# A change to a kernel

A Trainium2 kernel in raw Bass. Each change is traced through the code before it is run; then its result is given, and at the end why.

## The inputs

From the reference program:

~~~python
kernel_name = 'mk_conv_attn_hybrid_d2_conv_nhwc1024_r4_87fbb2'
~~~

The reference program's inputs, by name, type and shape:

~~~text
x: float32 [1, 32, 32, 256]
L0_conv_gate_w: float32 [256, 8]
L0_conv_w1: float32 [8, 256, 1024]
L0_conv_w3: float32 [8, 256, 1024]
L0_conv_w2: float32 [8, 1024, 256]
L1_attn_Wqkv: float32 [256, 768]
L1_attn_bqkv: float32 [768]
L1_attn_Wo: float32 [256, 256]
L1_attn_bo: float32 [256]
L1_ffn_router_w: float32 [8, 256]
L1_ffn_w1: float32 [256, 4096]
L1_ffn_w2: float32 [4096, 256]
~~~

## The kernel

This version passes the check below. Parts that the changes do not touch are left out, as marked.

~~~python
from contextlib import ExitStack
import concourse.bass as bass
from concourse import mybir
F32 = mybir.dt.float32
F32R = mybir.dt.float32r
F16 = mybir.dt.float16
I32 = mybir.dt.int32
U32 = mybir.dt.uint32
BF16 = mybir.dt.bfloat16
ALU = mybir.AluOpType
ACT = mybir.ActivationFunctionType
AX_X = mybir.AxisListType.X
P = 128
T = 1024
C = 256
KC = C // P
TT = T // P
HALF = 512
NH = T // HALF
E = 8
GROUP = 8
HEADS = 16
D = C // HEADS
HG = 4
GROUPS = HEADS // HG
QT = HALF // P
MASKED = -1e30
NT = 3
NB = NT * P
ROW = C + E
GN_EPS = LN_EPS = 1e-5
class Moe:
    def __init__(self, name, f, gated, nb):
        self.name, self.gated = name, gated
        self.nb = nb
        self.blocks = -(-T // nb)
        self.further = self.blocks - 1
        self.tiles = [(t, min(P, nb - t * P)) for t in range(-(-nb // P))]
        self.nf = f // P
        self.ups = KC * (2 if gated else 1)
        self.per_chunk = self.nf // 2
        self.cols = self.ups * P + C
        self.staged = 16 * (3 if gated else 2)
        self.bring_at = self.nf // 2 - 1
STEPS = [(qb, kt) for qb in range(NH) for kt in range(QT * (qb + 1))]
NSTEPS = len(STEPS)
def attention_order():
    def rows_of(g):
        pieces = []
        for pr in range(2):
            pieces += [("rows", g, 2 * pr + j, i, c) for j in range(2) for i in range(TT)
                       for c in range(1 + (i >= QT))]
            pieces.append(("maxcol", g, pr))
        at = pieces.index(("rows", g, 2, 3, 0)) + 1
        return pieces[:at] + [("maxrow", g, 0, th) for th in range(NH)] + pieces[at:]
    order = [("proj", qk, mt, th) for mt in range(KC) for qk in range(2) for th in range(NH)]
    values = [("v", tt) for tt in range(TT)]
    order += values[0:QT]
    for n, piece in enumerate(rows_of(0)):
        order.append(piece)
        if n % 4 == 3 and n // 4 + QT < TT:
            order.append(values[n // 4 + QT])
    for g in range(GROUPS):
        more = g + 1 < GROUPS
        rows = rows_of(g + 1) if more else []
        first = 3 if g else 0
        per = len(rows) / (HG * (NSTEPS - first))
        owed = 0.0
        for s in range(NSTEPS):
            for j in range(HG):
                order.append(("cols", g, s, j))
                if s == 0 and j == 1:
                    order += [("maxrow", g, 1, th) for th in range(NH)]
                if s >= first:
                    owed += per
                    while owed > 0.5 and rows:
                        order.append(rows.pop(0))
                        owed -= 1
                if j == 1 and s:
                    order.append(("values", g, s - 1))
                    if s - 1 == QT - 1:
                        order.append(("take", g, 0))
            if s == 1 and g:
                order.append(("out", g - 1, 1))
            if s == QT + 1:
                order.append(("out", g, 0))
            if not more and s == QT + 2:
                order += [("turn", 0, k) for k in range(KC)]
            if not more and s in (QT + 3, QT + 4):
                order += [("wo", 2 * (s - QT - 3)), ("wo", 2 * (s - QT - 3) + 1)]
        order += rows
        order += [("values", g, NSTEPS - 1), ("take", g, 1)]
    order += [("out", GROUPS - 1, 1)] + [("turn", 1, k) for k in range(KC)] + [("wo", tt) for tt in range(QT, TT)]
    return order
ORDER = attention_order()
BY_VECTOR = {piece: n for n, piece in enumerate(p for p in ORDER if p[0] in ("v", "rows", "maxrow", "out", "turn", "wo"))}
BY_SCALAR = {piece: n for n, piece in enumerate(p for p in ORDER if p[0] == "cols")}
PROJS = {piece: n for n, piece in enumerate(p for p in ORDER if p[0] == "proj")}
TURN_BANKS = 3
STACK_Q, STACK_K = ("hi", "hi", "lo"), ("hi", "lo", "hi")
STACKED = 3 * D
MAX_ROW = 2 * STACKED
STACK_DMAS = 2 * 2 * 3
def build(nc, x_d, xT_d, gate_d, w1_d, w3_d, w2_d, wqkv_d, bqkv_d, wo_d, bo_d, router_d, v1_d, v2_d, rows0_d, res0_d, rows1_d, res1_d):
    L0 = Moe("l0", w1_d.shape[2], True, 5 * P // 2)
    L1 = Moe("l1", v1_d.shape[1] // E, False, 3 * P)
    def at(name, shape, dt, offset):
        return nc.alloc_sbuf_tensor_at(name, shape, dt, offset=offset)
    cursor = [16512]
    def place(name, shape, dt, size=4):
        offset = cursor[0]
        n = size
        for s in shape[1:]:
            n *= s
        cursor[0] += (n + 31) // 32 * 32
        return at(name, shape, dt, offset), offset
    w_hi, WHI = place("w_hi", [P, L0.nf, 768], F32R)
    w_lo, WLO = place("w_lo", [P, L0.nf, 768], F32R)
    stage0, STG = place("stage0", [P, 2, L0.per_chunk * L0.cols], F32)
    xT, XT = place("xT", [P, KC, T], F32)
    xnT, XNT = place("xnT", [P, KC, T], F32)
    rows, _ = place("rows", [P, TT, ROW], F32)
    tok, _ = place("tok", [P, TT, C], F32)
    got, EXP = place("got", [P, 2, NT, ROW], F32)
    xg_hi, XG = place("xg_hi", [P, 2, KC, NB], F32R)
    xg_lo, _ = place("xg_lo", [P, 2, KC, NB], F32R)
    hot, _ = place("hot", [P, TT, NB], F16, 2)
    sil, _ = place("sil", [P, 2, NB], F32)
    prod, _ = place("prod", [P, 2, NB], F32)
    a_hi, _ = place("a_hi", [P, 2, NB], F32R)
    a_lo, _ = place("a_lo", [P, 2, NB], F32R)
    gated_y, _ = place("gated_y", [P, 2, NT, C], F32)
    got_o, _ = place("got_o", [P, NT, ROW], F32)
    xo_hi, _ = place("xo_hi", [P, KC, NB], F32R)
    xo_lo, _ = place("xo_lo", [P, KC, NB], F32R)
    hot_o, _ = place("hot_o", [P, TT, NB], F16, 2)
    gated_o, EXP_END = place("gated_o", [P, NT, C], F32)
    ident, _ = place("ident", [P, P], F32)
    identb, _ = place("identb", [P, P], BF16, 2)
    mask_q, _ = place("mask_q", [P, P], BF16, 2)
    mask_k, _ = place("mask_k", [P, P], BF16, 2)
    group_mat, _ = place("group_mat", [P, P], F32)
    before, _ = place("before", [P, P], BF16, 2)
    ones, _ = place("ones", [P, P], BF16, 2)
    n_places = max(m.blocks * m.nb for m in (L0, L1))
    places, _ = place("places", [P, n_places], F16, 2)
    token_of, _ = place("token_of", [P, TT, 2], F16, 2)
    spare_row, _ = place("spare_row", [P, NT], F32)
    sel, _ = place("sel", [P, TT, E], BF16, 2)
    pos, _ = place("pos", [P, TT, E + 1], F32)
    gate_of, _ = place("gate_of", [P, 2, NT], F32)
    count, _ = place("count", [P, E], I32)
    extra, _ = place("extra", [P, E], F32)
    extra2, _ = place("extra2", [P, E], F32)
    earlier, _ = place("earlier", [P, E, E], F32)
    extra_of, _ = place("extra_of", [P, E, E], F32)
    ran_before, _ = place("ran_before", [P, E], I32)
    found, _ = place("found", [P, 2, NT, 2], F32)
    found_o, _ = place("found_o", [P, NT, 2], F32)
    from_row, _ = place("from_row", [P, 2, NT], U32)
    to_row, _ = place("to_row", [P, 2, NT], U32)
    from_row_o, _ = place("from_row_o", [P, NT], U32)
    to_row_o, _ = place("to_row_o", [P, NT], U32)
    missing, _ = place("missing", [P, 2, NT], F32)
    gate_w, _ = place("gate_w", [P, KC, E], F32)
    router_w, _ = place("router_w", [P, KC, E], F32)
    stats, _ = place("stats", [P, KC, NH, 6], F32)
    small, _ = place("small", [P, 32], F32)
    tok_stats, _ = place("tok_stats", [P, TT, 6], F32)
    tok_mv, _ = place("tok_mv", [P, TT, 2], F32)
    std, _ = place("std", [P, TT], F32)
    rstd, _ = place("rstd", [P, TT], F32)
    rt, _ = place("rt", [P, 10, TT, E], F32)
    rs, _ = place("rs", [P, 10, TT], F32)
    order, _ = place("order", [P, TT, E], F32)
    eps, _ = place("eps", [P, 1], F32)
    bqk, _ = place("bqk", [P, 2, KC], F32)
    bv, _ = place("bv", [P, C], F32)
    key_ones, _ = place("key_ones", [P, 2], F32)
    v_sb, _ = place("v_sb", [P, TT, HEADS, 2 * D], F32)
    probs, PROBS = place("probs", [P, 2 * HG, HALF], F32)
    assert cursor[0] <= nc.sbuf_usable_end
    x_hi = at("x_hi", [P, KC, T], F32R, XT)
    x_lo = at("x_lo", [P, KC, T], F32R, XNT)
    stage1 = at("stage1", [P, 2, L1.per_chunk * L1.cols], F32, STG)
    q_st = at("q_st", [P, 2, 2, T], F32R, WHI)
    k_st = at("k_st", [P, 2, 2, 2, T], F32R, WHI + 16384)
    att = at("att", [P, KC, T], F32, XNT)
    att_tok = at("att_tok", [P, TT, C], F32, XT)
    bo = at("bo", [P, C], F32, STG + 20480)
    wo_sb = at("wo_sb", [P, KC, C], F32, STG + 21504)
    max_t = at("max_t", [P, 2, TT, P], F32, STG + 8192)
    taken = at("taken", [P, 2, HALF], F32, STG + 16384)
    qk_hi = at("qk_hi", [P, 2, KC, T], F32R, EXP)
    qk_lo = at("qk_lo", [P, 2, KC, T], F32R, EXP + 16384)
    wqkv_hi = at("wqkv_hi", [P, KC, 3 * C], F32R, EXP + 32768)
    wqkv_lo = at("wqkv_lo", [P, KC, 3 * C], F32R, EXP + 38912)
    rsum = at("rsum", [P, QT, HG], F32, EXP + 53248)
    maxes = at("maxes", [P, 2, HG, TT, 2], F32, EXP + 57344)
    assert EXP + 57856 <= EXP_END + NT * C * 4
    wqkv = at("wqkv", [P, KC, 3 * C], F32, PROBS)
    ctx = ExitStack()
    banks = ctx.enter_context(nc.psum_tensor("banks", [P, 8 * HALF], F32))
    bank = [banks[:, i * HALF:(i + 1) * HALF] for i in range(8)]
    def sem(name):
        return ctx.enter_context(nc.semaphore(name))
    x_in, gatew_in, routerw_in, attn_in, wo_in = (sem(n) for n in (
        "x_in", "gatew_in", "routerw_in", "attn_in", "wo_in"))
    tok_in = [sem(f"tok{th}_in") for th in range(NH)]
    pool_step, dve_step, dma_go = sem("pool_step"), sem("dve_step"), sem("dma_go")
    act_left, dve_left = sem("act_left"), sem("dve_left")
    ident_ready, blank_ready = sem("ident_ready"), sem("blank_ready")
    group_ready, spare_ready, consts_ready, cleared = (
        sem("group_ready"), sem("spare_ready"), sem("consts_ready"), sem("cleared"))
    gn_stats, gn_mean, gn_var, gn_std = sem("gn_stats"), sem("gn_mean"), sem("gn_var"), sem("gn_std")
    normed, xnT_ready, turned, rows_copied = sem("normed"), sem("xnT_ready"), sem("turned"), sem("rows_copied")
    ln_stats, ln_var, ln_std = sem("ln_stats"), sem("ln_var"), sem("ln_std")
    turned_hi, turned_lo = sem("turned_hi"), sem("turned_lo")
    logits_done, logits_centred, logits_exp = sem("logits_done"), sem("logits_centred"), sem("logits_exp")
    rows_ready, sel_ready, ranked, counts_ready, ran_ready = (
        sem("rows_ready"), sem("sel_ready"), sem("ranked"), sem("counts_ready"), sem("ran_ready"))
    moe_sems = {}
    for m in (L0, L1):
        moe_sems[m.name] = {n: sem(f"{m.name}_{n}") for n in (
            "res_in", "rows_out", "staged0", "staged1", "whi_done", "wlo_done",
            "hot_ready", "found", "from_ready", "missing", "to_ready", "gates", "gathered0", "gathered1", "xt", "xhi", "xlo",
            "up_done", "sil_done", "up_free", "a_hi_done", "a_ready", "a_free", "y_done", "gy_ready",
            "added", "all_added", "gy_free")}
        moe_sems[m.name].update({"o_" + n: sem(f"{m.name}_o_{n}") for n in (
            "hot_ready", "found", "from_ready", "missing", "to_ready", "gathered", "xt", "xhi", "xlo",
            "up_done", "sil_done", "prod_done", "a_hi_done", "a_ready", "a_free", "gy_ready", "added")})
    wqkv_hi_done, wqkv_lo_done = sem("wqkv_hi_done"), sem("wqkv_lo_done")
    proj_mm, proj_hi, proj_free = sem("proj_mm"), sem("proj_hi"), sem("proj_free")
    stacked = [[sem(f"stacked{par}{pr}") for pr in range(2)] for par in range(2)]
    key_rows, k_zeros = sem("key_rows"), sem("k_zeros")
    to_vector, by_vector = sem("to_vector"), sem("by_vector")
    to_scalar, by_scalar = sem("to_scalar"), sem("by_scalar")
    maxcol_ready, pv_done, taken_out, biased = sem("maxcol_ready"), sem("pv_done"), sem("taken_out"), sem("biased")
    def staging(m, b):
        st = (stage0 if m.gated else stage1)[:, b, :]
        n = m.ups * m.per_chunk * P
        return (st[:, 0:n].rearrange("p (u f) -> p u f", u=m.ups),
                st[:, n:n + m.per_chunk * C].rearrange("p (f c) -> p f c", c=C))
    def load_stage(eng, m, e, b):
        s = moe_sems[m.name][f"staged{b}"]
        w = m.per_chunk * P
        ups, downs = staging(m, b)
        if m.gated:
            for i, src in enumerate((w1_d, w3_d)):
                eng.dma_start(ups[:, KC * i:KC * (i + 1), :],
                              src[bass.ds(e, 1), :, b * w:(b + 1) * w].rearrange("a (k p) f -> p (a k) f", p=P)
                              ).then_inc(s, 16)
            eng.dma_start(downs, w2_d[bass.ds(e, 1), b * w:(b + 1) * w, :].rearrange(
                "a (f p) c -> p (a f) c", p=P)).then_inc(s, 16)
        else:
            eng.dma_start(ups, v1_d.rearrange("(k p) f -> p k f", p=P)[:, :, bass.ds(e * (m.nf * P) + b * w, w)]
                          ).then_inc(s, 16)
            eng.dma_start(downs, v2_d[bass.ds(e * (m.nf * P) + b * w, w), :].rearrange("(f p) c -> p f c", p=P)
                          ).then_inc(s, 16)
    def slot_parts(m, f, buf):
        ups, downs = staging(m, f // m.per_chunk)
        i = f % m.per_chunk
        n = m.ups * P
        return ((buf[:, f, 0:n].rearrange("p (u c) -> p u c", c=P), ups[:, :, i * P:(i + 1) * P]),
                (buf[:, f, n:n + C], downs[:, i, :]))
    def branch(eng, e, m, work):
        tokens = eng.value_load(count[0:1, bass.ds(e, 1)], min_val=0, max_val=T)
        def from_block(b, first):
            with eng.If(tokens > b * m.nb):
                if b == 1:
                    first = eng.value_load(ran_before[0:1, bass.ds(e, 1)], min_val=0, max_val=E * m.further)
                work(b, first + (b - 1))
                if b + 1 < m.blocks:
                    from_block(b + 1, first)
        from_block(1, None)
    block = ctx.enter_context(nc.Block())
    @block.sync
    def _(sp):
        s0, s1 = moe_sems["l0"], moe_sems["l1"]
        for k in range(KC):
            sp.dma_start(xT[:, k, :], xT_d[k * P:(k + 1) * P, :]).then_inc(x_in, 16)
        sp.dma_start(gate_w[:, :, :], gate_d.rearrange("(k p) e -> p k e", p=P)).then_inc(gatew_in, 16)
        load_stage(sp, L0, 0, 0)
        sp.dma_start(res0_d[0:T, :], x_d).then_inc(s0["res_in"], 16)
        load_stage(sp, L0, 0, 1)
        sp.wait_ge(spare_ready, 1)
        for d, s in ((res0_d, s0), (res1_d, s1)):
            sp.dma_start(d[T:T + NB, :].rearrange("(t p) c -> p t c", p=P), gated_o[:, :, :]
                         ).then_inc(s["res_in"], 16)
        sp.dma_start(router_w[:, :, :], router_d.rearrange("(k p) e -> p k e", p=P)).then_inc(routerw_in, 16)
        for i in range(2):
            for k in range(KC):
                lo = i * C + k * P
                sp.dma_start(bqk[:, i, k:k + 1], bqkv_d[lo:lo + P].rearrange("(p a) -> p a", a=1)
                             ).then_inc(attn_in, 16)
        sp.dma_start(bv[:, :], bqkv_d[2 * C:3 * C].partition_broadcast(P)).then_inc(attn_in, 16)
        sp.dma_start(wqkv[:, :, :], wqkv_d.rearrange("(k p) n -> p k n", p=P)).then_inc(attn_in, 16)
        def store_rows(m, rows_d):
            sp.wait_ge(rows_ready, 1 + (not m.gated))
            sp.wait_ge(rows_copied, TT // 2)
            sp.dma_start(rows_d.rearrange("(t p) c -> p t c", p=P), rows[:, :, :]
                         ).then_inc(moe_sems[m.name]["rows_out"], 16)
        store_rows(L0, rows0_d)
        with sp.Fori(1, E) as e:
            for b in range(2):
                sp.wait_ge(s0["wlo_done"], (e - 1) * L0.nf + (b + 1) * L0.per_chunk)
                load_stage(sp, L0, e, b)
        sp.wait_ge(s0["wlo_done"], E * L0.nf)
        for b in range(2):
            load_stage(sp, L1, 0, b)
        sp.wait_ge(s0["added"], 16 * NT * E)
        sp.wait_ge(s0["all_added"], 1)
        for th in range(NH):
            sp.dma_start(tok[:, QT * th:QT * (th + 1), :],
                         res0_d[th * HALF:(th + 1) * HALF, :].rearrange("(t p) c -> p t c", p=P)
                         ).then_inc(tok_in[th], 16)
        sp.wait_ge(s0["gy_ready"], E + 1)
        sp.dma_start(wo_sb[:, :, :], wo_d.rearrange("(k p) c -> p k c", p=P)).then_inc(wo_in, 16)
        sp.dma_start(bo[:, :], bo_d.partition_broadcast(P)).then_inc(wo_in, 16)
        sp.wait_ge(cleared, 1)
        sp.wait_ge(k_zeros, 1)
        for g in range(GROUPS):
            if g < 2:
                sp.wait_ge(proj_free, 2 * NH)
            else:
                sp.wait_ge(proj_free, len(PROJS))
                sp.wait_ge(by_scalar, BY_SCALAR["cols", g - 2, NSTEPS - 1, HG - 1] + 1)
            for pr in range(2):
                mt, a = (2 * g + pr) // QT, (2 * g + pr) % QT
                for h in range(2):
                    src = slice(2 * D * a + D * h, 2 * D * a + D * (h + 1))
                    for c in range(3):
                        dst = slice(STACKED * h + D * c, STACKED * h + D * (c + 1))
                        for qk, part, to in ((0, STACK_Q[c], q_st[dst, g % 2, pr, :]),
                                             (1, STACK_K[c], k_st[dst, g % 2, pr, h, :])):
                            sp.dma_start(to.bitcast(F32), (qk_hi if part == "hi" else qk_lo)[src, qk, mt, :].bitcast(F32)
                                         ).then_inc(stacked[g % 2][pr], 16)
        sp.wait_ge(by_vector, len(BY_VECTOR))
        sp.dma_start(res1_d[0:T, :].rearrange("(t p) c -> p t c", p=P), tok[:, :, :]).then_inc(s1["res_in"], 16)
        store_rows(L1, rows1_d)
        with sp.Fori(1, E) as e:
            for b in range(2):
                sp.wait_ge(s1["wlo_done"], (e - 1) * L1.nf + (b + 1) * L1.per_chunk)
                load_stage(sp, L1, e, b)
        sp.wait_ge(s1["added"], 16 * NT * E)
        sp.wait_ge(s1["all_added"], 1)
    @block.gpsimd
    def _(pool):
        n = [0]
        def link(ins):
            n[0] += 1
            ins.then_inc(pool_step, 1)
            pool.wait_ge(pool_step, n[0])
        for m in (L0, L1):
            pool.sem_inc(moe_sems[m.name]["gy_free"], 2)
        link(pool.memset(group_mat[:, :], 1.0 / GROUP))
        grouped = group_mat[:, :].rearrange("p (g c) -> p g c", c=GROUP)
        link(pool.affine_select(out=grouped, in_=grouped, compare_op=ALU.is_ge, fill=0.0, base=0,
                                pattern=[[-GROUP, P // GROUP], [0, GROUP]], channel_multiplier=1))
        link(pool.affine_select(out=grouped, in_=grouped, compare_op=ALU.is_ge, fill=0.0, base=GROUP - 1,
                                pattern=[[GROUP, P // GROUP], [0, GROUP]], channel_multiplier=-1))
        pool.memset(eps[:, :], GN_EPS).then_inc(group_ready, 1)
        pool.memset(gated_o[:, :, :], 0.0).then_inc(spare_ready, 1)
        pool.memset(hot[:, :, L0.nb:NB], 0.0)
        pool.memset(hot_o[:, :, L0.nb:NB], 0.0)
        pool.memset(gated_y[:, :, NT - 1, :], 0.0).then_inc(blank_ready, 1)
        link(pool.memset(ident[:, :], 0.0))
        link(pool.affine_select(out=ident[:, :], in_=ident[:, :], compare_op=ALU.not_equal, fill=1.0, base=0,
                                pattern=[[-1, P]], channel_multiplier=1))
        pool.sem_inc(ident_ready, 1)
        link(pool.memset(ones[:, :], 1.0))
        link(pool.affine_select(out=before[:, :], in_=ones[:, :], compare_op=ALU.is_gt, fill=0.0, base=0,
                                pattern=[[1, P]], channel_multiplier=-1))
        link(pool.iota(places[:, :], [[1, n_places]], base=0, channel_multiplier=0,
                       allow_small_or_imprecise_dtypes=True))
        link(pool.memset(token_of[:, :, :], 1.0))
        link(pool.iota(token_of[:, :, 0:1], [[P, TT]], base=0, channel_multiplier=1,
                       allow_small_or_imprecise_dtypes=True))
        link(pool.iota(spare_row[:, :], [[P, NT]], base=T, channel_multiplier=1,
                       allow_small_or_imprecise_dtypes=True))
        for e in range(E):
            link(pool.memset(order[:, :, e:e + 1], float(E - e)))
        link(pool.memset(earlier[:, :, :], 1.0))
        link(pool.affine_select(out=earlier[:, :, :], in_=earlier[:, :, :], compare_op=ALU.is_gt, fill=0.0, base=0,
                                pattern=[[1, E], [-1, E]], channel_multiplier=0))
        link(pool.tensor_copy(identb[:, :], ident[:, :]))
        link(pool.memset(mask_q[:, :], 0.0))
        link(pool.affine_select(out=mask_q[:, :], in_=mask_q[:, :], compare_op=ALU.is_ge, fill=MASKED, base=0,
                                pattern=[[-1, P]], channel_multiplier=1))
        link(pool.memset(mask_k[:, :], 0.0))
        link(pool.affine_select(out=mask_k[:, :], in_=mask_k[:, :], compare_op=ALU.is_ge, fill=MASKED, base=0,
                                pattern=[[1, P]], channel_multiplier=-1))
        link(pool.memset(v_sb[:, :, :, D:2 * D], 1.0))
        link(pool.memset(key_ones[:, :], 1.0))
        for base, sign in ((-MAX_ROW, 1), (MAX_ROW + 1, -1)):
            link(pool.affine_select(out=key_ones[:, :], in_=key_ones[:, :], compare_op=ALU.is_ge, fill=0.0,
                                    base=base, pattern=[[-2 * sign, 2]], channel_multiplier=sign))
        pool.sem_inc(consts_ready, 1)
        def gather(m, rows_d, e, par):
            s = moe_sems[m.name]
            pool.wait_ge(s["from_ready"], e + 1)
            pool.sem_inc(dma_go, 1)
            for t in range(NT):
                pool.indirect_dma_start(got[:, par, t, :], None, rows_d,
                                        bass.IndirectOffsetOnAxis(from_row[:, par, t:t + 1], 0)
                                        ).then_inc(s[f"gathered{par}"], 16)
        def further(m, rows_d, res_d, e, q):
            s = moe_sems[m.name]
            pool.wait_ge(s["o_from_ready"], q + 1)
            pool.sem_inc(dma_go, 1)
            for t in range(NT):
                pool.indirect_dma_start(got_o[:, t, :], None, rows_d,
                                        bass.IndirectOffsetOnAxis(from_row_o[:, t:t + 1], 0)
                                        ).then_inc(s["o_gathered"], 16)
            pool.wait_ge(s["o_to_ready"], q + 1)
            pool.wait_ge(s["o_gy_ready"], q + 1)
            pool.sem_inc(dma_go, 1)
            for t in range(NT):
                pool.indirect_dma_start(res_d, bass.IndirectOffsetOnAxis(to_row_o[:, t:t + 1], 0),
                                        gated_o[:, t, :], None, compute_op=ALU.add
                                        ).then_inc(s["o_added"], 16)
            pool.wait_ge(s["o_added"], 16 * NT * (q + 1))
            pool.sem_inc(dma_go, 1)
        def experts(m, rows_d, res_d):
            s = moe_sems[m.name]
            def expert(e, par, more):
                branch(pool, e, m, lambda b, q: further(m, rows_d, res_d, e, q))
                if more:
                    gather(m, rows_d, e + 2, par)
                pool.wait_ge(s["to_ready"], e + 1)
                pool.wait_ge(s["gy_ready"], e + 2)
                pool.sem_inc(dma_go, 1)
                for t in range(NT):
                    pool.indirect_dma_start(res_d, bass.IndirectOffsetOnAxis(to_row[:, par, t:t + 1], 0),
                                            gated_y[:, par, t, :], None, compute_op=ALU.add
                                            ).then_inc(s["added"], 16)
                pool.wait_ge(s["added"], 16 * NT * (e + 1))
                pool.sem_inc(s["gy_free"], 1)
            pool.wait_ge(s["rows_out"], 16)
            pool.wait_ge(s["res_in"], 32)
            if m.gated:
                pool.wait_ge(moe_sems["l1"]["res_in"], 16)
            gather(m, rows_d, 0, 0)
            gather(m, rows_d, 1, 1)
            pool.wait_ge(ran_ready, 1 + (not m.gated))
            with pool.Fori(0, E // 2 - 1) as pair:
                e = 2 * pair
                expert(e, 0, True)
                expert(e + 1, 1, True)
            expert(E - 2, 0, False)
            expert(E - 1, 1, False)
            pool.sem_inc(s["all_added"], 1)
        experts(L0, rows0_d, res0_d)
        pool.wait_ge(moe_sems["l0"]["gy_ready"], E + 1)
        pool.memset(k_st[:, 1].bitcast(F32), 0.0).then_inc(cleared, 1)
        pool.memset(max_t[:, :, :, :], 0.0).then_inc(cleared, 1)
        pool.wait_ge(wo_in, 32)
        pool.wait_ge(normed, TT)
        for tt in range(TT):
            ins = pool.tensor_tensor(tok[:, tt, :], tok[:, tt, :], bo[:, :], ALU.add)
        ins.then_inc(biased, 1)
        experts(L1, rows1_d, res1_d)
    @block.tensor
    def _(pe):
        done = [0]
        def three(out, pairs, start, stop):
            terms = [(wh, xh) for wh, wl, xh, xl in pairs] + [(wh, xl) for wh, wl, xh, xl in pairs] + \
                    [(wl, xh) for wh, wl, xh, xl in pairs]
            for i, (w, x) in enumerate(terms):
                last = pe.matmul(out, w, x, start=start and i == 0, stop=stop and i == len(terms) - 1)
            return last
        def logits(weights):
            for tt in range(TT):
                for k in range(KC):
                    mm = pe.matmul(bank[7][:, tt * E:(tt + 1) * E], xnT[:, k, tt * P:(tt + 1) * P],
                                   weights[:, k, :], start=k == 0, stop=k == KC - 1)
            mm.then_inc(logits_done, 1)
        def rank(i):
            pe.wait_ge(sel_ready, i + 1)
            pe.matmul(bank[6][:, 0:TT * E], before[:, :], sel[:, :, :], start=True, stop=True)
            for d in range(1, TT):
                pe.matmul(bank[6][:, d * E:TT * E], ones[:, :], sel[:, 0:TT - d, :], start=False, stop=True,
                          skip_group_check=True)
            for tt in range(TT):
                mm = pe.matmul(bank[5][:, 0:E], ones[:, :], sel[:, tt, :], start=tt == 0, stop=tt == TT - 1)
            mm.then_inc(ranked, 1)
        def find(out, one_hot):
            for t in range(NT):
                for tt in range(TT):
                    mm = pe.matmul(out[:, 2 * t:2 * t + 2], one_hot[:, tt, t * P:(t + 1) * P],
                                   token_of[:, tt, :], start=tt == 0, stop=tt == TT - 1)
            return mm
        def turn(m, out, source, k):
            for t, n in m.tiles:
                mm = pe.transpose(out[:, t * P:t * P + n], source[0:n, t, k * P:(k + 1) * P], ident[0:n, 0:n])
            return mm
        def up_products(m, f, h, g, hi, lo):
            for kind, out in enumerate((h, g)[:m.ups // KC]):
                mm = three(out, [(w_hi[:, f, (KC * kind + k) * P:(KC * kind + k + 1) * P],
                                  w_lo[:, f, (KC * kind + k) * P:(KC * kind + k + 1) * P],
                                  hi[:, k, 0:m.nb], lo[:, k, 0:m.nb]) for k in range(KC)], True, True)
            return mm
        def down_products(m, f, par, wait_lo):
            n = m.ups * P
            w_parts = w_hi[:, f, n:n + C], w_lo[:, f, n:n + C]
            for t, rows_n in m.tiles:
                for i in range(2):
                    pe.matmul(bank[4 + t][0:rows_n, 0:C], a_hi[:, par, t * P:t * P + rows_n], w_parts[i],
                              start=f == 0 and i == 0, stop=False)
            wait_lo()
            for t, rows_n in m.tiles:
                mm = pe.matmul(bank[4 + t][0:rows_n, 0:C], a_lo[:, par, t * P:t * P + rows_n], w_parts[0],
                               start=False, stop=f == m.nf - 1)
            return mm
        def further(m, e, q, last=None):
            s = moe_sems[m.name]
            pe.wait_ge(s["o_hot_ready"], q + 1)
            pe.wait_ge(s["from_ready"], e + 2 if last is None else last)
            find(bank[7], hot_o).then_inc(s["o_found"], 1)
            pe.wait_ge(s["o_from_ready"], q + 1)
            pe.wait_ge(s["o_gathered"], 16 * NT * (q + 1))
            for k in range(KC):
                if k:
                    pe.wait_ge(s["o_xlo"], KC * q + k)
                turn(m, bank[7], got_o, k).then_inc(s["o_xt"], 1)
            pe.wait_ge(s["o_xlo"], KC * (q + 1))
            pe.wait_ge(s["wlo_done"], (e + 1) * m.nf)
            for f in range(m.nf):
                up_products(m, f, bank[1][:, 0:m.nb], bank[3][:, 0:m.nb], xo_hi, xo_lo).then_inc(s["o_up_done"], 1)
                pe.wait_ge(s["o_a_hi_done"], m.nf * q + f + 1)
                if f == 0:
                    pe.wait_ge(s["gy_ready"], e + 1)
                down_products(m, f, 1, lambda: pe.wait_ge(s["o_a_ready"], m.nf * q + f + 1)
                              ).then_inc(s["o_a_free"], 1)
            pe.wait_ge(s["o_gy_ready"], q + 1)
            pe.wait_ge(s["o_a_free"], m.nf * (q + 1))
        def experts(m):
            s = moe_sems[m.name]
            x_banks = (bank[7], bank[7]) if m.gated else (bank[2], bank[3])
            def up(e, par, f):
                pe.wait_ge(s["wlo_done"], e * m.nf + f + 1)
                pe.wait_ge(s["up_free"], e * m.nf + f + 1)
                up_products(m, f, bank[f % 2][:, 0:m.nb], bank[2 + f % 2][:, 0:m.nb], xg_hi[:, par], xg_lo[:, par]
                            ).then_inc(s["up_done"], 1)
            def down(e, f):
                if f == 0:
                    pe.wait_ge(s["gy_ready"], e + 1)
                pe.wait_ge(s["a_hi_done"], e * m.nf + f + 1)
                down_products(m, f, f % 2, lambda: pe.wait_ge(s["a_ready"], e * m.nf + f + 3)
                              ).then_inc(s["a_free"], 1)
            def locate(e):
                pe.wait_ge(s["hot_ready"], e + 1)
                pe.wait_ge(s["from_ready"], e)
                pe.wait_ge(s["xlo"], KC * (e - 1))
                find(bank[7], hot).then_inc(s["found"], 1)
            def bring(e, par, k, located):
                if k == 0:
                    pe.wait_ge(s["from_ready"], located)
                    pe.wait_ge(s[f"gathered{par}"], 8 * NT * (e - par) + 16 * NT)
                elif m.gated:
                    pe.wait_ge(s["xlo"], KC * e + k)
                turn(m, x_banks[k], got[:, par], k).then_inc(s["xt"], 1)
            def expert(e, par, more):
                located = e + 3 if more == 2 else E
                branch(pe, e, m, lambda b, q: further(m, e, q, min(e + 2, E) if more < 2 else None))
                if more == 2:
# ... lines 567 to 593 left out
            expert(E - 1, 1, 0)
        for m in (L0, L1):
            pe.sem_inc(moe_sems[m.name]["a_free"], m.nf)
        pe.wait_ge(group_ready, 1)
        pe.wait_ge(gn_stats, 1)
        pe.matmul(bank[0][:, 0:KC], group_mat[:, :], small[:, 0:KC], start=True, stop=True).then_inc(gn_mean, 1)
        pe.wait_ge(gn_stats, 2)
        pe.matmul(bank[1][:, 0:KC], group_mat[:, :], small[:, KC:2 * KC], start=True, stop=True
                  ).then_inc(gn_var, 1)
        pe.wait_ge(gatew_in, 16)
# ... lines 604 to 614 left out
        rank(0)
        experts(L0)
        def turn_rows(i):
            for tt in range(TT):
                pe.wait_ge(normed, i * TT + tt + 1)
                for k in range(KC):
                    mm = pe.transpose(bank[2 * k + tt // QT][:, (tt % QT) * P:(tt % QT + 1) * P],
                                      rows[:, tt, k * P:(k + 1) * P], ident[:, :])
                    if tt % QT == QT - 1:
                        mm.then_inc(turned, 1)
# ... lines 625 to 627 left out
        def vector_bank(piece):
            n = BY_VECTOR[piece]
            if n >= TURN_BANKS:
                pe.wait_ge(by_vector, n - TURN_BANKS + 1)
            return bank[n % TURN_BANKS]
        def scalar_bank(piece):
            n = BY_SCALAR[piece]
            if n >= TURN_BANKS:
                pe.wait_ge(by_scalar, n - TURN_BANKS + 1)
            return bank[3 + n % TURN_BANKS]
        for piece in ORDER:
            kind = piece[0]
            if kind == "proj":
# ... lines 641 to 645 left out
                three(bank[6 + n % 2][:, :],
                      [(wqkv_hi[:, k, col:col + P], wqkv_lo[:, k, col:col + P],
                        x_hi[:, k, th * HALF:(th + 1) * HALF],
                        x_lo[:, k, th * HALF:(th + 1) * HALF]) for k in range(KC)],
                      True, True).then_inc(proj_mm, 1)
            elif kind == "v":
                tt = piece[1]
                out = vector_bank(piece)
                three(out[:, 0:C],
                      [(x_hi[:, k, tt * P:(tt + 1) * P], x_lo[:, k, tt * P:(tt + 1) * P],
                        wqkv_hi[:, k, 2 * C:3 * C], wqkv_lo[:, k, 2 * C:3 * C]) for k in range(KC)],
                      True, True).then_inc(to_vector, 1)
            elif kind == "rows":
                g, j, i, c = piece[1:]
# ... lines 660 to 662 left out
                mm = pe.matmul(out[:, 0:max(w, 2 * P)], q_st[0:MAX_ROW, g % 2, j // 2, i * P:(i + 1) * P],
                               k_st[0:MAX_ROW, g % 2, j // 2, j % 2, c * HALF:c * HALF + max(w, 2 * P)],
                               start=True, stop=True)
                if c == i // QT:
                    mm = pe.matmul(out[:, w - P:w], identb[:, :], mask_q[:, :], start=False, stop=True,
                                   skip_group_check=True)
                mm.then_inc(to_vector, 1)
            elif kind == "maxrow":
# ... lines 671 to 676 left out
            elif kind == "cols":
# ... lines 678 to 685 left out
                mm = pe.matmul(out[:, c1:HALF], k_st[:, g % 2, j // 2, j % 2, kt * P:(kt + 1) * P],
                               q_st[:, g % 2, j // 2, qb * HALF + c1:(qb + 1) * HALF], start=True, stop=True)
                if kt >= QT * qb:
                    mm = pe.matmul(out[:, c0:c0 + P], identb[:, :], mask_k[:, :], start=False, stop=True,
                                   skip_group_check=True)
                mm.then_inc(to_scalar, 1)
            elif kind == "values":
# ... lines 693 to 738 left out
    def _(act):
        def tokens_std(i):
            act.wait_ge(ln_var, i + 1)
            act.activation(std[:, :], tok_mv[:, :, 1], ACT.Sqrt, bias=eps[:, 0:1]).then_inc(ln_std, 1)
        def exp_logits(i):
            act.wait_ge(logits_centred, i + 1)
            act.activation(rt[:, 1], rt[:, 0], ACT.Exp).then_inc(logits_exp, 1)
        def split_hi(m, e, f):
            s = moe_sems[m.name]
            act.wait_ge(s[f"staged{f // m.per_chunk}"], m.staged * (e + 1))
            act.wait_ge(s["a_free"], e * m.nf + f + 1)
            for dst, src in slot_parts(m, f, w_hi):
                ins = act.activation(dst, src, ACT.Copy)
            ins.then_inc(s["whi_done"], 1)
# ... lines 753 to 765 left out
        def experts(m):
            s = moe_sems[m.name]
            def round_x(e, par, k):
                act.wait_ge(s["xt"], KC * e + k + 1)
                b = bank[7] if m.gated else bank[2 + k]
                act.activation(xg_hi[:, par, k, 0:m.nb], b[:, 0:m.nb], ACT.Copy).then_inc(s["xhi"], 1)
# ... lines 772 to 784 left out
            def expert(e, par, more):
                for f in range(m.nf):
                    stage(e, f)
                    if f == 0:
                        split_hi(m, e, m.nf - 2)
                        split_hi(m, e, m.nf - 1)
                        branch(act, e, m, lambda b, q: further(m, e, q))
                    elif f >= 2 and more:
                        split_hi(m, e + 1, f - 2)
                    if more and f == m.bring_at:
                        for k in range(KC):
                            round_x(e + 1, 1 - par, k)
# ... lines 797 to 799 left out
            with act.Fori(0, E // 2 - 1) as pair:
                e = 2 * pair
                expert(e, 0, True)
                expert(e + 1, 1, True)
            expert(E - 2, 0, True)
            expert(E - 1, 1, False)
        act.wait_ge(group_ready, 1)
        act.wait_ge(gn_var, 1)
        act.activation(small[:, 8:8 + KC], bank[1][:, 0:KC], ACT.Sqrt, bias=eps[:, 0:1]).then_inc(gn_std, 1)
        for f in range(L0.nf - 2):
            split_hi(L0, 0, f)
        for i in range(TT // 2):
            act.wait_ge(turned, i + 1)
            act.activation(rows[:, 2 * i:2 * i + 2, 0:C], bank[2 + i][:, :].rearrange("p (t c) -> p t c", c=C),
                           ACT.Copy).then_inc(rows_copied, 1)
            if i == 0:
                exp_logits(0)
        experts(L0)
        tokens_std(0)
        for th in range(NH):
# ... lines 820 to 862 left out
    def _(dve):
        n_link = [0]
        def link(ins):
            n_link[0] += 1
            ins.then_inc(dve_step, 1)
            dve.wait_ge(dve_step, n_link[0])
        def f32(ap):
            return ap.bitcast(F32)
# ... lines 871 to 886 left out
        def over(col):
            return col.unsqueeze(2).to_broadcast([P, TT, E])
# ... lines 889 to 897 left out
            def top(values, value, hot, tmp):
                link(dve.tensor_reduce(value, values, AX_X, ALU.max))
                link(dve.tensor_tensor(hot, values, over(value), ALU.is_equal))
                if first_of_ties:
                    link(dve.tensor_tensor(tmp, hot, order[:, :, :], ALU.mult))
                    link(dve.tensor_reduce(rs[:, 8], tmp, AX_X, ALU.max))
                    link(dve.tensor_tensor(hot, tmp, over(rs[:, 8]), ALU.is_equal))
# ... lines 905 to 929 left out
        def one_hots(m, out, e, b):
            for tt in range(TT):
                ins = dve.tensor_scalar(out[:, tt, 0:m.nb], places[:, b * m.nb:(b + 1) * m.nb],
                                        pos[:, tt, bass.ds(e, 1)], None, ALU.is_equal)
            return ins
        def split_lo(m, e, f):
            s = moe_sems[m.name]
            dve.wait_ge(s["whi_done"], e * m.nf + f + 1)
            for (hi, src), (lo, _) in zip(slot_parts(m, f, w_hi), slot_parts(m, f, w_lo)):
                ins = dve.tensor_tensor(lo, src, f32(hi), ALU.subtract)
            ins.then_inc(s["wlo_done"], 1)
# ... lines 941 to 976 left out
        def sum_further(m):
            link(dve.tensor_scalar(extra[:, :], count[:, :], float(m.nb), None, ALU.is_gt))
            for b in range(2, m.blocks):
                link(dve.tensor_scalar(extra2[:, :], count[:, :], float(b * m.nb), None, ALU.is_gt))
                link(dve.tensor_tensor(extra[:, :], extra[:, :], extra2[:, :], ALU.add))
            link(dve.tensor_tensor(extra_of[:, :, :], earlier[:, :, :],
                                   extra[:, :].unsqueeze(1).to_broadcast([P, E, E]), ALU.mult))
            link(dve.tensor_reduce(extra2[:, :], extra_of[:, :, :], AX_X, ALU.add))
            dve.tensor_copy(ran_before[:, :], extra2[:, :]).then_inc(ran_ready, 1)
        def experts(m):
# ... lines 987 to 1001 left out
            def located(e, par):
                dve.wait_ge(s["found"], e + 1)
                numbers = bank[7][:, 0:2 * NT].rearrange("p (t c) -> p t c", c=2)
                dve.tensor_copy(found[:, par], numbers)
                dve.tensor_copy(from_row[:, par, :], numbers[:, :, 0]).then_inc(s["from_ready"], 1)
            def destination(e, par):
                dve.wait_ge(s["from_ready"], e + 1)
                dve.scalar_tensor_tensor(out=missing[:, 0, :], in0=found[:, par, :, 1], scalar=0.0,
                                         in1=spare_row[:, :], op0=ALU.is_equal, op1=ALU.mult
                                         ).then_inc(s["missing"], 1)
                dve.wait_ge(s["missing"], e + 1)
                dve.wait_ge(s["gy_free"], e + 1)
                dve.tensor_tensor(to_row[:, par, :], missing[:, 0, :], found[:, par, :, 0], ALU.add
                                  ).then_inc(s["to_ready"], 1)
            def rest_x(e, par):
                for k in range(KC):
                    dve.wait_ge(s["xhi"], KC * e + k + 1)
                    b = bank[7] if m.gated else bank[2 + k]
                    dve.tensor_tensor(xg_lo[:, par, k, 0:m.nb], b[:, 0:m.nb], f32(xg_hi[:, par, k, 0:m.nb]), ALU.subtract
                                      ).then_inc(s["xlo"], 1)
                dve.tensor_copy(gate_of[:, par, :], got[:, par, :, bass.ds(e + C, 1)].rearrange("p t a -> p (t a)")
                                ).then_inc(s["gates"], 1)
            def expert(e, par, more):
# ... lines 1025 to 1042 left out
                for t, rows_n in m.tiles:
                    ins = dve.tensor_scalar(gated_y[0:rows_n, par, t, :], bank[4 + t][0:rows_n, 0:C],
                                            gate_of[0:rows_n, par, t:t + 1],
                                            None, ALU.mult)
# ... lines 1047 to 1062 left out
            expert(E - 1, 1, 0)
        for m in (L0, L1):
            s = moe_sems[m.name]
            dve.sem_inc(s["up_free"], 2)
# ... lines 1067 to 1087 left out
        ins.then_inc(xnT_ready, 1)
        for f in range(L0.nf - 2):
            split_lo(L0, 0, f)
        dve.wait_ge(blank_ready, 1)
        routing(0, False)
        experts(L0)
        dve.wait_ge(moe_sems["l0"]["gy_ready"], E + 1)
        dve.memset(k_st[:, 0].bitcast(F32), 0.0).then_inc(k_zeros, 1)
        layer_norm(0)
# ... lines 1097 to 1171 left out
        for f in range(L1.nf - 2):
            split_lo(L1, 0, f)
        routing(1, True)
        experts(L1)
    ctx.close()
def kernel(x, L0_conv_gate_w, L0_conv_w1, L0_conv_w3, L0_conv_w2, L1_attn_Wqkv, L1_attn_bqkv, L1_attn_Wo,
# ... lines 1178 to 1199 left out
    for name, a in named:
        arrays[f"in_{name}"] = a
        args.append(nc.dram_tensor(f"in_{name}", a.shape, mybir.dt.from_np(a.dtype), kind="ExternalInput").ap())
    args.append(nc.dram_tensor("rows0", (T, ROW), F32, kind="Internal").ap())
    args.append(nc.dram_tensor("res0", (T + NB, C), F32, kind="Internal").ap())
    args.append(nc.dram_tensor("rows1", (T, ROW), F32, kind="Internal").ap())
    args.append(nc.dram_tensor("out", (T + NB, C), F32, kind="ExternalOutput").ap())
    build(nc, *args)
    r = run_bass_kernel_spmd(nc, [arrays], core_ids=[0])
    out = r.results[0]["out"]
    return np.ascontiguousarray(out[:T]).reshape(x.shape)
~~~

## The check

Each version is built for the chip and then run in the instruction-level simulator with its race detector on. The run must end, and the outputs must be finite and agree with the reference within bounds. A version can fail by a data race, a semaphore race, a deadlock, NaN or inf, wrong values, a read of memory that it has not written, or a refusal by the build. The simulator fills memory that was never written with NaN and refuses most reads of bytes that still belong to an earlier tile.

## Change 1, to the kernel above

~~~diff
--- before.py
+++ after.py
@@ -102,7 +102,7 @@
 MAX_ROW = 2 * STACKED
 STACK_DMAS = 2 * 2 * 3
 def build(nc, x_d, xT_d, gate_d, w1_d, w3_d, w2_d, wqkv_d, bqkv_d, wo_d, bo_d, router_d, v1_d, v2_d, rows0_d, res0_d, rows1_d, res1_d):
-    L0 = Moe("l0", w1_d.shape[2], True, 5 * P // 2)
+    L0 = Moe("l0", w1_d.shape[2], True, P)
     L1 = Moe("l1", v1_d.shape[1] // E, False, 3 * P)
     def at(name, shape, dt, offset):
         return nc.alloc_sbuf_tensor_at(name, shape, dt, offset=offset)
~~~

### Trace

1. The single hunk changes `L0.nb` from 320 to 128. `NB` = 384 and `NT` = 3 stay. For L0, `blocks` goes from 4 to 8 and `further` from 3 to 7. `tiles` goes from [(0,128),(1,128),(2,64)] to [(0,128)]. This touches `places`, `hot`, `hot_o`, `xg_*`, `gated_y`, banks 4 to 6 of the down products, the depth of `branch`, and the scatter of L0. L1 is unchanged: nb 384, 3 blocks.

2. Space and the places table. `n_places` = max(8·128, 3·384) = 1152, where it was max(1280, 1152) = 1280. At 2 bytes that is 256 bytes less per partition, so `cursor[0] <= nc.sbuf_usable_end` still holds. Block b reads `places[:, b * m.nb:(b + 1) * m.nb]`; the last block, b = 7, reads 896..1023, inside 1152.

3. Are the one-hot columns past 128 defined? `find` reads `one_hot[:, tt, t * P:(t + 1) * P]` for t = 0, 1, 2, so it reads columns 0..383. `one_hots` writes columns 0..127. `pool.memset(hot[:, :, L0.nb:NB], 0.0)` and its `hot_o` twin now write 128..383. Both memsets are scaled by `L0.nb`, and DVE reaches `routing(0, False)` and `experts(L0)` after `blank_ready`, whose increment comes from a later Pool instruction. The columns are covered in value.

4. Index lists for t = 1 and 2. With those one-hots zero, `numbers` is (0, 0) on each row. `from_row` is 0, so the gather fetches row 0, which is legal. `destination` gives `missing` = `spare_row` wherever the found count is 0. For t = 1 `to_row` is therefore 1024 + 128 + p, that is 1152..1279, inside res0's 1408 rows. No index goes out of bounds.

5. Up and down products. `up_products` uses `bank[f % 2][:, 0:128]` and the matching `xg_hi[:, par]` columns 0..127; `turn` fills exactly those 128 columns from `got` tile 0. `down_products` loops over `m.tiles`, so only bank 4 is accumulated, rows 0..127. Reader and writer agree: the DVE evacuation also loops over `m.tiles`.

6. What writes `gated_y` now? The evacuation is `for t, rows_n in m.tiles:` with output `gated_y[0:rows_n, par, t, :]`, so for L0 only t = 0 is written. The other printed writer is `pool.memset(gated_y[:, :, NT - 1, :], 0.0)`, which covers t = 2 only and does not scale with `L0.nb`. Before the change the DVE loop filled t = 0 and 1 and 64 rows of t = 2, so the memset was enough. Now t = 1 has no printed writer for either `par`.

7. Who reads t = 1? In Pool's `expert(0, 0, True)`, after `to_ready` >= 1 and `gy_ready` >= 2, the loop `for t in range(NT)` issues three `indirect_dma_start` calls with source `gated_y[:, par, t, :]` and `compute_op=ALU.add`. The t = 1 call reads 128 partitions × 256 floats of `gated_y[:, 0, 1, :]`. No condition skips it; a wait cannot supply the bytes either.

8. Could an alias have put values there earlier? `gated_y` lies between EXP and EXP_END. The printed overlays on that range are `qk_hi`, `qk_lo`, `wqkv_hi`, `wqkv_lo`, `rsum` and `maxes`, all belonging to attention, which follows L0's experts. `wqkv`, loaded early, is at PROBS, beyond EXP_END. The zero source `gated_o` is a separate place. Parts of DVE's `experts` and `expert` are left out, but the printed initialisation handles only the last tile.

9. Does the destination excuse it? The values go to spare rows 1152..1279 of res0, and `tok` loads only rows 0..1023, so the final output need not contain them. The DMA nevertheless reads never-written SBUF, which holds NaN in the simulator. The check names such a read as a failure in itself.

10. Remaining place: deeper branching. `branch` now nests seven Ifs and calls `work(b, first + (b - 1))`, with `max_val` 56. `sum_further` sums thresholds for b = 1..7, so q advances once per further block. The printed o_ waits count from q consistently. `gated_o` was zeroed for all three tiles, so its scatter is defined. The further bodies of ACT and DVE are left out; nothing printed shows a hang.

11. Forecast: the certain fault is the t = 1 accumulate of expert 0, reading `gated_y[:, 0, 1, :]` before any printed write, on every schedule. It should surface as a read of unwritten memory, with NaN on the way as the neighbouring description.

Verdict before the run: it reads memory that it has not written, or goes out of bounds (chance of passing: 8 in 100).

### Result

The version read memory that it had not written, or went out of bounds.

~~~text
RuntimeError: Attempt to read data for sbuf tensor gated_y_64 (id: 21) accessed memory that's uninitialized
~~~

## Trying a fix

Steps 6, 7 and 11 found it: `gated_y_64` is `gated_y`, whose t = 1 slice the scatter reads unwritten; 64 and id 21 are the build's labels. The memset must start at the first tile not filled whole, `L0.nb // P` = 1, for both `par`.

~~~diff
--- before.py
+++ after.py
@@ -364,5 +364,5 @@
         pool.memset(hot[:, :, L0.nb:NB], 0.0)
         pool.memset(hot_o[:, :, L0.nb:NB], 0.0)
-        pool.memset(gated_y[:, :, NT - 1, :], 0.0).then_inc(blank_ready, 1)
+        pool.memset(gated_y[:, :, L0.nb // P:NT, :], 0.0).then_inc(blank_ready, 1)
         link(pool.memset(ident[:, :], 0.0))
         link(pool.affine_select(out=ident[:, :], in_=ident[:, :], compare_op=ALU.not_equal, fill=1.0, base=0,
~~~

Tiles 1 and 2 become zero before `blank_ready`, which DVE awaits before `experts(L0)`; tile 0 is written by the evacuation. The scatter then adds zeros to spare rows. No space or semaphore count changes. The remaining risk is the seven-deep branching and the left-out further bodies, which the first fault may have hidden; the printed waits on q look consistent, so passing is likely. Chance of passing: 84 in 100.

The patched version passed the check.

The pass confirms that zeroing `gated_y` from `L0.nb // P` on closes the read. It also shows that the seven nested `If`s build and that the blocks which the inputs reached ran right in the simulator, left-out further bodies included. Block b runs only where an expert has more than 128·b tokens, and the printed text does not say how deep the inputs went. The patched version was not run on a chip. The patch cures the fault and gives up nothing of the change: `L0.nb` stays 128, and no wait is added. The slice now follows `L0.nb`, as the memsets of `hot` and `hot_o` do.

## Why change 1 failed

The deciding rule is the stated check: a DMA's read of SBUF never written fails, wherever the values go. With nb = 320 the evacuation filled t = 0, t = 1 and 64 rows of t = 2, and the memset covered the rest.

By the code, only the checker objects. The values for t = 1 land on spare rows of res0 that `tok` does not load. That the chip's result stays right is not run.

The trace in hindsight. The forecast was right, by the right cause. Steps 6 and 7 decided it: the writer follows `m.tiles`, the memset covers only `NT - 1`, and the reader follows `range(NT)`.

Steps 6 and 8 leaned on printed lines, since parts of VectorE's `experts` and `expert` are left out; the message settles that no unseen line filled the whole of the buffer in time. Step 10's absence of a hang rested on left-out `further` bodies; the patched version, which keeps nb = 128, now supports it in the simulator for the blocks that the inputs reached.

To carry over. When a change shrinks a per-layer tile count, compare each buffer's writer loop with its reader loop: where the reader still runs over a fixed `NT`, either bound it by the writer's tiles or initialise every part that the writer no longer fills, not only the last tile.
